# A change to a kernel

A Trainium2 kernel in raw Bass for eight cores. Each change is traced through the code before it is run; then its result is given, and at the end why.

## The inputs

From the reference program:

~~~python
kernel_name = 'mk_sandwich_d2_jaxref_1024_3e81e3'
~~~

The reference program's inputs, by name, type and shape, before any split over the cores:

~~~text
L0_attn_x: float32 [8, 4096, 1024]
L0_attn_gamma: float32 [1024]
L0_attn_w_qkv: float32 [3072, 1024]
L0_attn_w_out: float32 [1024, 1024]
L0_ffn_rhs: float32 [1024, 1024]
L1_attn_gamma: float32 [1024]
L1_attn_w_qkv: float32 [3072, 1024]
L1_attn_w_out: float32 [1024, 1024]
L1_ffn_qweights: int32 [6, 1024, 1024]
L1_ffn_scales: float32 [6, 1024, 64]
L1_ffn_biases: float32 [6, 1024]
L1_ffn_lora_a: float32 [6, 32, 1024]
L1_ffn_lora_b: float32 [6, 1024, 32]
L1_ffn_ln_gamma: float32 [3, 1024]
L1_ffn_ln_beta: float32 [3, 1024]
~~~

## The kernel

This version passes the check below. Parts that the changes do not touch are left out, as marked.

~~~python
import numpy as np
import ml_dtypes
import concourse.bass as bass
import concourse.mybir as mybir
from concourse.bass_utils import run_bass_kernel_spmd
F32 = mybir.dt.float32
BF16 = mybir.dt.bfloat16
I32 = mybir.dt.int32
AF = mybir.ActivationFunctionType
ALU = mybir.AluOpType
AX = mybir.AxisListType
BF = ml_dtypes.bfloat16
SEQ = 4096
D = 1024
NT = SEQ // 128
# ... lines 16 to 18 left out
NF = D // 128
SCALE_ATTN = float(DH) ** -0.5
C1 = float(np.sqrt(128.0))
MAGIC = 12582912.0
# ... lines 23 to 25 left out
class Prog:
# ... lines 27 to 55 left out
        self.dc = 0
# ... lines 57 to 62 left out
    def c(self, name):
        return self.counts.get(name, 0)
    def add(self, eng, fn, waits=(), inc=None, dma=False, chain=True):
        amt = 16 if dma else 1
        incs = inc if isinstance(inc, (list, tuple)) else ([inc] if inc else [])
        out = []
        for s in incs:
            self.sem(s)
            self.counts[s] += amt
            out.append((s, amt))
        ws = [(s, v) for (s, v) in waits if s is not None and v > 0]
        for s, _ in ws:
            self.sem(s)
        self.steps.append((eng, fn, ws, out[:1], dma, chain))
        for extra in out[1:]:
            self.steps.append((eng, _nop, [], [extra], False, True))
        return self.counts[incs[0]] if incs else 0
    def barrier(self):
        ws = [(s, self.c(s)) for s in self.counts if self.c(s) > 0]
        for eng in self.ENGINES:
            self.add(eng, _nop, waits=ws)
    def emit(self):
        steps = self.steps
        with self.nc.Block() as block:
            for eng_name in self.ENGINES:
                def mk(name):
                    def f(eng):
                        hw = {}
                        own = {}
                        for (e, fn, waits, incs, dma, chain) in steps:
# ... lines 93 to 100 left out
                            for (s, v) in waits:
# ... lines 102 to 116 left out
class Mem:
    def __init__(self, nc):
# ... lines 119 to 130 left out
        self.epscol = A("epscol", [128, 1], F32)
        self.eps11 = A("eps11", [1, 1], F32)
        self.cols = A("cols", [128, 16], F32)
# ... lines 134 to 174 left out
        self.qT = A("qT", [128, 8, 512], BF16, alias="xnT", sub=8192)
# ... lines 176 to 188 left out
        self.ps2 = [nc.alloc_psum_tensor(f"pp{i}", [128, 1024], F32) for i in range(4)]
        self.pf = [self.ps2[i // 2][:, i % 2 * 512:(i % 2 + 1) * 512] for i in range(6)]
        self.pb32 = [self.ps2[3][:, i * 512:(i + 1) * 512] for i in range(2)]
        self.pb = [b.bitcast(BF16).rearrange("p (a b) -> p a b", b=128) for b in self.pb32]
    def _at(self, name, shape, dtype, alias=None, sub=0):
        esize = {F32: 4, BF16: 2, I32: 4}[dtype]
        nbytes = int(np.prod(shape[1:])) * esize
# ... lines 196 to 203 left out
def col(M, i):
    return M.cols[:, i:i + 1]
def col2(M, i):
    return M.cols2[:, i:i + 1]
def emit_consts(p, M, io):
    nc = p.nc
    idb = nc.inline_tensor(np.eye(128, dtype=BF), "identb_c")
    p.add("sync", lambda e: e.dma_start(out=M.ident_bf[:], in_=idb.ap()),
          inc="dc", dma=True)
    p.add("vector", lambda e: e.memset(M.ones_col[:], 1.0), inc="vc")
    p.add("vector", lambda e: e.memset(M.onesK1[:], 1.0), inc="vc")
    p.add("vector", lambda e: e.memset(M.ones128[:], 1.0), inc="vc")
    p.add("vector", lambda e: e.memset(M.epscol[:], 1e-5), inc="vc")
    p.add("vector", lambda e: e.memset(M.eps11[:], 1e-5), inc="vc")
    for key, dst in (("gcols", M.gcol), ("lgcols", M.lgcol), ("lbcols", M.lbcol),
                     ("bcols", M.bcol)):
        if key in io:
            p.add("sync", lambda e, ap=io[key], dst=dst: e.dma_start(out=dst[:], in_=ap),
                  inc="dc", dma=True)
    p.dc = p.c("dc")
    p.vc = p.c("vc")
def engine_queues(p):
    def PE(fn, *waits, inc=False):
        p.add("tensor", fn, waits=[w for w in waits if w], inc="mm" if inc else None)
        return ("mm", p.c("mm"))
    def DV(fn, *waits):
        return ("ve", p.add("vector", fn, waits=[w for w in waits if w], inc="ve"))
    def AC(fn, *waits):
        return ("ae", p.add("scalar", fn, waits=[w for w in waits if w], inc="ae", chain=False))
    def GP(fn, *waits):
        return ("ge", p.add("gpsimd", fn, waits=[w for w in waits if w], inc="ge"))
    def DMA(out, in_, sem, *waits):
        v = p.add("sync", lambda e: e.dma_start(out=out, in_=in_),
                  waits=[w for w in waits if w], inc=sem, dma=True, chain=False)
        return (sem, v)
    return PE, DV, AC, GP, DMA
def rsqrt_eps(DV, var, y, vh, t, *waits):
    DV(lambda e: e.tensor_scalar(vh, var, 1e-5, -0.5, ALU.add, ALU.mult), *waits)
    DV(lambda e: e.tensor_scalar(y.bitcast(I32), vh.bitcast(I32), -0.5, 519526879.0,
                                 ALU.mult, ALU.add))
    for _ in range(3):
# ... lines 245 to 250 stand in the diff
        self.end = nc.sbuf_top
        self.at = {}
        def put(name, shape, dt, at=None):
            nonlocal off
            size = int(np.prod(shape[1:])) * {F32: 4, BF16: 2, I32: 4}[dt]
            o = off if at is None else at
            t = nc.alloc_sbuf_tensor_at("s_" + name, shape, dt, offset=o)
            if at is None:
                off += (size + 31) & ~31
            assert o + size <= self.end, (name, o + size, self.end)
            self.at[name] = o
            return t, o
        self.kT, okT = put("kT", [128, 8, 4096], BF16)
        self.v, ov = put("v", [128, 32, 1024], BF16)
        self.bst, _ = put("bst", [128, 2, 2, 6], F32)
        self.mv, _ = put("mv", [128, 2, 2], F32)
        self.r8, _ = put("r8", [128, 4], F32)
        self.y8, _ = put("y8", [128, 4], F32)
        self.t8, _ = put("t8", [128, 4], F32)
        self.cf, _ = put("cf", [128, 2, 2], F32)
        self.kmax, _ = put("kmax", [128, 8, 8], F32)
        self.qmax, _ = put("qmax", [128, 8, 8], F32)
# ... lines 273 to 278 stand in the diff
        self.xnT, oxn = put("xnT", [128, 2, 8, 512], BF16)
        self.qst, oq = put("qst", [128, 8, 512], BF16)
        self.x, ox = put("x", [128, 3, 1024], F32)
        self.prep, opr = put("prep", [128, 2, 1024], BF16)
        self.sq, _ = put("sq", [128, 4, 512], BF16)
        self.wst = [put(f"wst{i}", [128, 1024], F32,
                        at=ov + 61440 - 4096 * i if i < 12 else okT + (i - 12) * 8192 + 4096)[0]
                    for i in range(20)]
        self.wo = self.wq
        self.wost = [put(f"wost{i}", [128, 1024], F32, at=(owk if i < 4 else owv) + i % 4 * 4096)[0]
                     for i in range(8)]
# ... lines 290 to 300 stand in the diff
    PE, DV, AC, GP, DMA = engine_queues(p)
    def rsqrt(v, y, t, n):
        v, y, t = v[:, 0:n], y[:, 0:n], t[:, 0:n]
        DV(lambda e: e.tensor_scalar(t.bitcast(I32), v.bitcast(I32), 1, None,
                                     ALU.logical_shift_right))
        DV(lambda e: e.tensor_scalar(y.bitcast(I32), t.bitcast(I32), -1.0, 1597463007.0,
                                     ALU.mult, ALU.add))
        for _ in range(3):
            DV(lambda e: e.tensor_mul(t, y, y))
            DV(lambda e: e.tensor_mul(t, t, v))
            DV(lambda e: e.tensor_scalar(t, t, -0.5, 1.5, ALU.mult, ALU.add))
            tok = DV(lambda e: e.tensor_mul(y, y, t))
        return tok
    pf = [t[:] for t in M.pf]
    DV(lambda e: e.memset(S.sel[:, 0, :], 1.0 / 32.0))
    sel_ok = DV(lambda e: e.memset(S.sel[:, 1, :], 1.0 / 128.0))
    gq_ok = DV(lambda e: e.tensor_scalar(S.gq[:], gc, SCALE_ATTN, None, ALU.mult), ("dc", p.dc))
    x_free = [None, None, None]
    x_in = {}
    def load_x(t):
        b = t % 3
        x_in[t] = DMA(S.x[:, b, :], x_src[t * 128:(t + 1) * 128, :], f"sx{b}", x_free[b])
# ... lines 323 to 326 left out
    def prep_stats(t0):
        for i in (0, 1):
            xs = S.x[:, (t0 + i) % 3, :]
            for hf in (0, 1):
                DV(lambda e, xs=xs, i=i, hf=hf: e.bn_stats(
                    S.bst[:, i, hf, :], xs[:, hf * 512:(hf + 1) * 512]), x_in[t0 + i])
            DV(lambda e, i=i: e.bn_aggr(S.mv[:, i, :], S.bst[:, i, :, :]))
        r8, y8, cf = S.r8, S.y8, S.cf
        DV(lambda e: e.tensor_scalar(r8[:, 0:2], S.mv[:, :, 1], 1e-5, None, ALU.add))
        DV(lambda e: e.tensor_copy(r8[:, 2:4], S.mv[:, :, 1]))
# ... lines 337 to 339 left out
        DV(lambda e: e.tensor_scalar(r8[:, 2:4], r8[:, 2:4], 32.0, 1e-12, ALU.mult, ALU.max))
        DV(lambda e: e.reciprocal(r8[:, 0:2], r8[:, 2:4]))
        DV(lambda e: e.tensor_mul(r8[:, 0:2], r8[:, 0:2], y8[:, 0:2]))
        DV(lambda e: e.tensor_scalar(cf[:, :, 1], r8[:, 0:2], 32.0, None, ALU.mult))
        for i in (0, 1):
            t, b = t0 + i, (t0 + i) % 3
            tok = DV(lambda e, i=i, b=b: e.tensor_scalar(
                S.prep[:, i, :], S.x[:, b, :], S.mv[:, i, 0:1], cf[:, i, 1:2],
                ALU.subtract, ALU.mult), prep_free[i])
            x_free[b] = tok
            applied[t] = tok
            if t + 3 < NT:
                load_x(t + 3)
    xn_ready = {}
    def transposes(t):
        C, i, s = t // 4, t % 2, (t // 4) % 2
        for j in range(NF):
            tok = PE(lambda e, j=j, i=i: e.transpose(
                M.pb[i][:, j, :], S.prep[:, i, j * 128:(j + 1) * 128], M.ident_bf[:]),
                *((applied[t], pb_free[i], ("dc", p.dc)) if j == 0 else ()), inc=(j == NF - 1))
        prep_free[i] = tok
        ev = DV(lambda e, t=t, i=i, s=s: e.tensor_copy(
            S.xnT[:, s, :, (t % 4) * 128:(t % 4 + 1) * 128], M.pb[i][:]), tok, xnT_free[s])
# ... lines 363 to 367 left out
    def load_w(m, off, tiles, *waits):
        for fi in tiles:
            w_in[m, fi] = DMA(stage(m, fi)[:], wqkvT[fi * 128:(fi + 1) * 128, off:off + D],
                              f"sw{m}{fi}", *waits)
    def cast_w(m, wb, g, engines):
        toks = {}
        for fi in range(NF):
            src, eng = stage(m, fi), engines[fi % len(engines)]
            if eng == "v":
                toks["v"] = DV(lambda e, fi=fi, src=src: e.tensor_scalar(
                    wb[:, fi, :], src[:], g[:, fi:fi + 1], None, ALU.mult), w_in[m, fi], gq_ok)
# ... lines 379 to 412 left out
    for C in range(NQ):
        s = C % 2
        xr = xn_ready.get(C)
        xn = made[C] if made else S.xnT[:, s]
        sq_tok = {}
        qe = None
        def norm(i):
            nonlocal nn
            b = nn % 2
            mv = PE(lambda e, i=i, b=b: e.matmul(pf[4 + b], M.ones128[:], S.sq[:, i % 4, :],
# ... lines 423 to 485 left out
    A_mm = tok
    sq_done = sq_tok[15]
    for C in range(1, NQ):
        DV(lambda e, C=C: e.tensor_max(S.kmax[:, :, C], S.kmax[:, :, C], S.kmax[:, :, C - 1]))
# ... lines 490 to 493 left out
    q_free = [A_mm, A_mm]
# ... lines 495 to 500 left out
    for fi in range(NF):
        for hf in (0, 1):
# ... lines 503 to 505 left out
        wo_ok = DV(lambda e, fi=fi: e.tensor_scalar(
# ... lines 507 to 511 left out
    st = {"rs": nrm_free[0], "misc": nrm_free[1]}
# ... lines 513 to 536 left out
    def emit_exp(i):
        qt, h, pr = steps[i]
        b, w, sl = i % 2, width(qt, pr), i % 4
        tok = AC(lambda e, b=b, w=w, sl=sl, h=h, qt=qt: e.activation(
            S.probs[:, sl, 0:w], PS[b][:, 0:w], AF.Exp, bias=S.negM[:, h, qt:qt + 1], scale=1.0),
            s_tok[i], negM_ok, probs_free[sl])
        s_free[b] = (tok,)
        if pr >= 2 * qt:
            step = 512 if pr == 2 * qt else 256
            view = S.probs[:, sl, 0:2 * step].rearrange("p (a b) -> p a b", b=step)[:, :, 0:128]
            tok = GP(lambda e, view=view: e.affine_select(
                view, view, [[0, 2], [1, 128]], ALU.is_ge, 0.0, base=0, channel_multiplier=-1), tok)
        return tok
    def emit_AV(i, ready):
# ... lines 551 to 553 left out
        for k, (kc, q0, c0) in enumerate(pieces(qt, pr)):
            first, last = (pr == 0 and k == 0), (pr == n - 1 and k == 1)
            tok = PE(lambda e, kc=kc, q0=q0, c0=c0, sl=sl, h=h, po=po, first=first, last=last: e.matmul(
                po[:, q0:512], S.v[:, kc, h * 128:(h + 1) * 128], S.probs[:, sl, c0:c0 + 512 - q0],
                start=first, stop=last, skip_group_check=True),
                *((ready, v_last, po_free[h % 2]) if k == 0 else ()), inc=last)
        return tok
    def emit_RS(i, toks):
        qt, h, pr = steps[i]
        for k, (kc, q0, c0) in enumerate(pieces(qt, pr - 1) + pieces(qt, pr)):
            sl = (i - 1 + k // 2) % 4
            if qt == 0:
                out, ones = RS[:, q0:512], M.ones128[:]
                first = k == 0
            else:
                out, ones = RS[32 * k:32 * k + 32, q0:512], M.ones128[:, 0:32]
                first = pr == 1
            tok = PE(lambda e, out=out, ones=ones, sl=sl, c0=c0, q0=q0, first=first, pr=pr, qt=qt: e.matmul(
                out, ones, S.probs[:, sl, c0:c0 + 512 - q0], start=first,
                stop=(pr == 2 * qt + 1), skip_group_check=True),
                *((st["rs"], *toks) if k == 0 else ()), inc=(k == 3))
        probs_free[(i - 1) % 4] = probs_free[i % 4] = tok
        return tok
    def head_end(qt, h, av, rs):
        k = h % 2
        hi, lo = S.hi[:, k, :], S.lo[:, k, :]
        DV(lambda e: e.tensor_copy(hi, RS), rs, hl_free[k], wo_ok)
        d = DV(lambda e: e.tensor_sub(lo, RS, hi))
        st["rs"] = d
        def later():
            w = S.sel[:, 1 if qt == 0 else 0, :]
            PE(lambda e: e.matmul(MISC, w, hi, start=True, stop=False, skip_group_check=True),
               d, st["misc"], sel_ok)
            t = PE(lambda e: e.matmul(MISC, w, lo, start=False, stop=True, skip_group_check=True),
                   inc=True)
            hl_free[k] = t
            r = DV(lambda e: e.reciprocal(S.rcp[:, k, :], MISC), t)
            st["misc"] = r
# ... lines 592 to 594 left out
            st["feat", qt] = f
        return later
    xb_in, xb_free = {}, [A_mm, A_mm, A_mm]
    x_free_A = list(x_free)
    def load_xb(t):
        b = t % 3
        xb_in[t] = DMA(S.x[:, b, :], x_src[t * 128:(t + 1) * 128, :], f"sx{b}", xb_free[b], x_free_A[b])
    for t in range(3):
        load_xb(t)
    def out_group(qt, n):
        tt, hf = n // 2, n % 2
        t, ys = qt * 4 + tt, tt % 2
        for fi in range(NF):
            tok = PE(lambda e, fi=fi, tt=tt, hf=hf: e.matmul(
                MISC, S.feat[:, qt % 2, fi, tt * 128:(tt + 1) * 128],
                S.wo[:, fi, hf * 512:(hf + 1) * 512], start=(fi == 0), stop=(fi == NF - 1),
                skip_group_check=True),
                *((st["feat", qt], st["misc"], wo_ok) if fi == 0 else ()), inc=(fi == NF - 1))
        feat_free[qt % 2] = tok
        DV(lambda e: e.bn_stats(S.bst[:, 0, hf, :], MISC), tok)
        st["misc"] = DV(lambda e: e.tensor_copy(S.y[:, ys, hf * 512:(hf + 1) * 512], MISC), y_free[ys])
        if hf == 1:
            DV(lambda e: e.bn_aggr(S.mv[:, 0, :], S.bst[:, 0, :, :]))
            DV(lambda e: e.tensor_scalar(S.r8[:, 0:1], S.mv[:, 0, 1:2], 1e-5, None, ALU.add))
            rsqrt(S.r8, S.y8, S.t8, 1)
            b = t % 3
            r = DV(lambda e: e.scalar_tensor_tensor(
                S.x[:, b, :], S.y[:, ys, :], S.y8[:, 0:1], S.x[:, b, :], ALU.mult, ALU.add), xb_in[t])
            y_free[ys] = r
            xb_free[b] = DMA(x_dst[t * 128:(t + 1) * 128, :], S.x[:, b, :], f"so{b}", r)
# ... lines 625 to 630 stand in the diff
    todo = []
    out_q = []
    for i in range(N):
        qt, h, pr = steps[i]
        ready[i] = emit_exp(i)
        if i + 2 < N:
            emit_S(i + 2)
        if pr == 0 and h == 0:
            if qt > 0 and qt + 1 < NQ:
                q_free[(qt + 1) % 2] = last_S[qt - 1]
                load_q(qt + 1)
        av = emit_AV(i, ready[i])
        if pr % 2 == 1:
            rs = emit_RS(i, [ready[i - 1], ready[i]])
        if pr == 2 * qt + 1:
            todo.append((i + 2, head_end(qt, h, av, rs)))
        while todo and todo[0][0] <= i:
# ... lines 648 to 653 stand in the diff
    for _, f in todo:
        f()
    for n in range(8):
        out_group(NQ - 1, n)
class MidMem:
    def __init__(self, nc, S):
# ... lines 660 to 667 stand in the diff
        small = k + 63488
        def col(name, shape, dt=F32):
            nonlocal small
            t = put(name, shape, dt, small)
            small += (int(np.prod(shape[1:])) * 4 + 31) & ~31
            assert small <= k + 65536
            return t
        self.bst, self.bs2 = col("bst", [128, 2, 6]), col("bs2", [128, 2, 6])
        self.mv, self.mv2 = col("mv", [128, 2, 2]), col("mv2", [128, 2, 2])
        self.amax, self.sd, self.rstd = [col(n, [128, 2]) for n in ("amax", "sd", "rstd")]
        self.ls, self.inv, self.eps = col("ls", [128, 2]), col("inv", [128, 2]), col("eps", [128, 3, 2])
        self.sum, self.ssq = col("sum", [128, 2, 2]), col("ssq", [128, 2])
        self.m1, self.v1, self.s1 = [col(n, [128, 2]) for n in ("m1", "v1", "s1")]
# ... lines 681 to 707 stand in the diff
    w_in = {}
    def load_w(n):
        m, fi = wlist[n]
        off = (D, 0, 2 * D)[m]
        w_in[n] = DMA(S.x[:, n % 3, :], wqkvT[fi * 128:(fi + 1) * 128, off:off + D], f"sx{n % 3}",
                      F["st"][n % 3])
    def cast_w(n):
        m, fi = wlist[n]
        wb, g = ((S.wk, gc), (S.wq, S.gq[:]), (S.wv, gc))[m]
        F["st"][n % 3] = GP(lambda e: e.tensor_scalar(
            wb[:, fi, :], S.x[:, n % 3, :], g[:, fi:fi + 1], 0.0, ALU.mult, ALU.add),
# ... lines 719 to 751 stand in the diff
            for hf in (0, 1):
                DV(lambda e, t=t, hf=hf: e.bn_stats(Z.bst[:, hf, :], X(t)[:, hf * 512:hf * 512 + 512]),
# ... lines 754 to 769 stand in the diff
        DV(lambda e: e.reciprocal(Z.ls[:], Z.ls[:]))
        DV(lambda e: e.scalar_tensor_tensor(Z.inv[:], Z.ls[:], -1.0, Z.rstd[:], ALU.mult, ALU.mult))
        rdy["p2"] = DV(lambda e: e.scalar_tensor_tensor(Z.eps[:, n % 3, :], Z.ls[:], 1e-5, Z.ls[:],
                                                        ALU.mult, ALU.mult))
# ... lines 774 to 815 stand in the diff
            a = rdy["z"] = AC(lambda e, i=i: e.activation(
                Z.y[:, i, :], Z.y[:, i, :], AF.Identity, bias=Z.nb1[:, i:i + 1],
# ... lines 818 to 825 stand in the diff
                DV(lambda e, t=t, hf=hf: e.bn_stats(Z.bs2[:, hf, :], X(t)[:, hf * 512:hf * 512 + 512]),
# ... lines 827 to 834 stand in the diff
        DV(lambda e: e.scalar_tensor_tensor(Z.cf[:], Z.l2[:], 32.0, Z.sve[:], ALU.mult, ALU.mult),
           rdy.get("xn"))
        d = rdy["l1"] = DV(lambda e: e.scalar_tensor_tensor(Z.nb[:], Z.mv2[:, :, 0], -1.0, Z.cf[:],
# ... lines 838 to 889 stand in the diff
                nw += 1
    return Z.xn
class FfnMem:
    def __init__(self, nc, base):
        off = (base + 31) & ~31
        end = nc.sbuf_top
        def put(name, shape, dt, at=None):
            nonlocal off
            size = int(np.prod(shape[1:])) * {F32: 4, BF16: 2, I32: 4}[dt]
            o = off if at is None else at
            t = nc.alloc_sbuf_tensor_at("f_" + name, shape, dt, offset=o)
            if at is None:
                off += (size + 31) & ~31
            assert o + size <= end, (name, o + size, end)
            return t, o
# ... lines 905 to 908 left out
        self.bb = [put(f"bb{i}", [128, 1024], F32, at=yg[2 + i // 2][1] + i % 2 * 4096)[0]
                   for i in range(3)]
        self.xp, _ = put("xp", [128, 2, 1024], F32)
        self.prep, _ = put("prep", [128, 2, 1024], BF16)
        self.r, _ = put("r", [128, 2, 512], F32)
        self.u, _ = put("u", [128, 2, 512], BF16)
        self.sq, _ = put("sq", [128, 5, 512], BF16)
        self.qi, oqi = put("qi", [128, 2, 1024], I32)
        self.qf, _ = put("qf", [128, 2, 1024], F32, at=oqi)
        self.yf, _ = put("yf", [128, 2, 1024], F32, at=oqi)
        self.sc, osc = put("sc", [128, 2, 1024], F32)
        self.h.append(put("h5", [128, 8, 512], BF16, at=osc)[0])
        self.la, ola = put("la", [32, 2, 1024], BF16)
        self.lb, _ = put("lb", [32, 2, 1024], BF16)
        self.xf, _ = put("xf", [128, 2, 1024], F32, at=ola)
        self.laf, olf = put("laf", [32, 1024], F32)
        self.b5f, _ = put("b5f", [64, 1024], F32, at=olf)
        self.b5, _ = put("b5", [64, 1024], BF16)
        self.s32, _ = put("s32", [64, 128], BF16)
        self.bst, _ = put("bst", [128, 2, 6], F32)
        self.bsp, _ = put("bsp", [128, 2, 6], F32)
        self.mv, _ = put("mv", [128, 2], F32)
        self.cf, _ = put("cf", [128, 2, 4], F32)
        self.rr, _ = put("rr", [128, 2, 4], F32)
        self.ws, _ = put("ws", [128, 2], F32)
        self.bc, _ = put("bc", [128, 3, 8], F32)
        self.neg1, _ = put("neg1", [128, 1], F32)
def emit_f1(p, M, F, io):
    qwT, scT, laN, lbT = io["qwT"], io["scT"], io["laN"], io["lbT"]
    brow, x_src, x_dst = io["brow"], io["x_src"], io["x_dst"]
    PE, DV, AC, GP, DMA = engine_queues(p)
    pf = M.pf
    ident = M.ident_bf[:]
    LORA, ST, TR = M.ps2[2], M.pb32[1], M.pb[0]
    S = {"h_free": [None] * 6, "prep_free": [None] * 2, "xp_free": [None] * 2, "tr_free": None,
         "q_free": [None] * 2, "s_free": [None] * 2, "l_free": [None] * 2, "lora_free": None,
# ... lines 945 to 951 left out
    def load_xp(t):
        b = t % 2
        xp_in[t] = DMA(F.xp[:, b, :], x_src[t * 128:(t + 1) * 128, :], f"fx{b}", S["xp_free"][b])
    def pro_stats(t):
        b = t % 2
        xs, cf = F.xp[:, b, :], F.cf[:, b, :]
        for hf in (0, 1):
            DV(lambda e, hf=hf: e.bn_stats(F.bsp[:, hf, :], xs[:, hf * 512:(hf + 1) * 512]),
               xp_in[t])
        DV(lambda e: e.bn_aggr(F.mv[:], F.bsp[:]))
        rsqrt_eps(DV, F.mv[:, 1:2], cf[:, 0:1], cf[:, 2:3], cf[:, 3:4], S["prep_free"][b])
        d = DV(lambda e: e.scalar_tensor_tensor(cf[:, 1:2], F.mv[:, 0:1], -1.0, cf[:, 0:1],
                                                ALU.mult, ALU.mult))
        prepped[t] = S["xp_free"][b] = AC(lambda e: e.activation(
            F.prep[:, b, :], xs, AF.Identity, bias=cf[:, 1:2], scale=cf[:, 0:1]), d)
        if t + 2 < NT:
            load_xp(t + 2)
    def pro_transpose(t):
        g, b = t // 4, t % 2
        for j in range(NF):
            tok = PE(lambda e, j=j: e.transpose(TR[:, j, :], F.prep[:, b, j * 128:(j + 1) * 128],
                                                ident),
                     *((prepped[t], S["tr_free"], ("dc", p.dc)) if j == 0 else ()),
                     inc=(j == NF - 1))
        S["prep_free"][b] = tok
        hb = h_buf[g]
        free = S["h_free"][hb] if g > 5 else (S["s_free"][0] if g == 5 else None)
# ... lines 979 to 993 left out
    def prep_w(i, j):
# ... lines 995 to 997 left out
        a = AC(lambda e: e.activation(qf, F.qi[:, s, :], AF.Identity, bias=F.neg1[:],
                                      scale=1.0 / 7.5), d1, neg1_ok)
        g = S["s_free"][s] = GP(lambda e: e.tensor_mul(qf, qf, F.sc[:, s, :]), a, d2)
        for hf in (0, 1):
# ... lines 1002 to 1037 left out
    def Y1(g, blk, hook):
        i, hb, yb = 2 * blk, h_buf[g], g % 4
        sqt = []
        for oc in range(NF):
            b = bank()
            for j in range(NF):
                tok = PE(lambda e, j=j, oc=oc, b=b: e.matmul(
# ... lines 1045 to 1047 left out
                    inc=(j == NF - 1))
# ... lines 1049 to 1060 left out
        rs = F.r[:, k, :]
# ... lines 1062 to 1067 left out
        def act(ocs):
            for oc in ocs:
# ... lines 1070 to 1073 left out
                g_ready[g] = S["u_free"][n] = AC(lambda e, oc=oc, n=n: e.activation(
                    F.yg[yb][:, oc, :], F.u[:, n, :], AF.Gelu, bias=M.lbcol[:, blk, oc:oc + 1],
                    scale=M.lgcol[:, blk, oc:oc + 1]), d, ("dc", p.dc))
# ... lines 1077 to 1079 left out
    def Y2(g, blk, hook):
        i, hb, yb = 2 * blk + 1, h_buf[g], g % 4
        for oc in range(NF):
            b = bank()
            for j in range(NF):
                tok = PE(lambda e, j=j, oc=oc, b=b: e.matmul(
# ... lines 1086 to 1088 left out
                    inc=(j == NF - 1))
# ... lines 1090 to 1099 left out
    def Y2_last(g, hook):
        hb, yb = h_buf[g], g % 4
        def tile(tt):
            t, k = g * 4 + tt, tt % 2
            cols = slice(tt * 128, (tt + 1) * 128)
# ... lines 1105 to 1123 left out
            rr = F.rr[:, k, :]
# ... lines 1125 to 1128 left out
            for hf, b in enumerate(bs):
                a = S["m_free"][b] = AC(lambda e, b=b, hf=hf: e.activation(
                    F.yf[:, k, hf * 512:(hf + 1) * 512], pf[b], AF.Identity, bias=rr[:, 1:2],
                    scale=rr[:, 0:1]), d, S["yf_free"][k], S["q_free"][0], S["q_free"][1])
# ... lines 1133 to 1150 left out
    first = [(f, t) for t in range(16) for f in (pro_stats, pro_transpose)]
# ... lines 1152 to 1158 left out
    for i in range(3):
        DV(lambda e, i=i: e.reduce_sum(F.ws[:, 0:1], F.bb[i][:], axis=AX.X), bb_in[i])
        DV(lambda e: e.tensor_scalar(F.ws[:, 1:2], F.ws[:, 0:1], 1.0 / D, None, ALU.mult))
        bc_ok = DV(lambda e, i=i: e.tensor_scalar(F.bc[:, i, :], M.bcol[:, 2 * i, :], F.ws[:, 1:2],
                                                  None, ALU.subtract), ("dc", p.dc))
    def pro(t):
        return [lambda: pro_stats(t), lambda: pro_transpose(t)]
    plan = {u: {oc: [] for oc in range(NF)} for u in range(48)}
    for n, (f, t) in enumerate(first):
        plan[n // 8][n % 8].append(lambda f=f, t=t: f(t))
    for n in range(40):
        plan[n // 2][(2, 7)[n % 2]].append(lambda: next(ws_))
# ... lines 1171 to 1183 left out
    def b5_prep():
        nonlocal b5_ok
        d = DMA(F.b5f[:], brow[5:6, :].broadcast_to([64, D]), "fla", S["laf_free"])
# ... lines 1187 to 1193 left out
    for batch in range(2):
        gs = [batch * 4 + k for k in range(4)]
        for blk in range(3):
            for kind in (1, 2):
                for g in gs:
# ... lines 1199 to 1203 left out
                    if kind == 1:
# ... lines 1205 to 1211 left out
def _new_prog():
# ... lines 1213 to 1215 left out
    M = Mem(nc)
    return nc, p, M
def _finish(p):
    p.add("sync", _nop, waits=[(s, p.c(s)) for s in ("do0", "do1")])
    p.emit()
def build_fused_program():
    nc, p, M = _new_prog()
    S = AttnMem(nc, M._offsets["sqjunk"])
    x = nc.dram_tensor("x", [SEQ, D], F32, kind="ExternalInput").ap()
    out = nc.dram_tensor("out", [SEQ, D], F32, kind="ExternalOutput").ap()
    xbuf = nc.dram_tensor("xbuf", [SEQ, D], F32, kind="Internal").ap()
    wqkvT0 = nc.dram_tensor("wqkvT0", [D, 3 * D], F32, kind="ExternalInput").ap()
    woutT0 = nc.dram_tensor("woutT0", [D, D], F32, kind="ExternalInput").ap()
    wqkvT1 = nc.dram_tensor("wqkvT1", [D, 3 * D], F32, kind="ExternalInput").ap()
    woutT1 = nc.dram_tensor("woutT1", [D, D], F32, kind="ExternalInput").ap()
    gcols = nc.dram_tensor("gcols", [128, 2, 8], F32, kind="ExternalInput").ap()
    rhsT = nc.dram_tensor("rhsT", [D, D], F32, kind="ExternalInput").ap()
    qwT = nc.dram_tensor("qwT", [6, D, D], I32, kind="ExternalInput").ap()
    scT = nc.dram_tensor("scT", [6, 64, D], F32, kind="ExternalInput").ap()
    laN = nc.dram_tensor("laN", [6, 32, D], F32, kind="ExternalInput").ap()
    brow = nc.dram_tensor("brow", [6, D], F32, kind="ExternalInput").ap()
    lbT = nc.dram_tensor("lbT", [6, 32, D], F32, kind="ExternalInput").ap()
# ... lines 1238 to 1252 stand in the diff
    emit_attn(p, M, S, io, 1, made)
    p.barrier()
    io = dict(base, x_src=xbuf, x_dst=out, qwT=qwT, scT=scT, laN=laN, lbT=lbT, brow=brow)
    emit_f1(p, M, FfnMem(nc, M._offsets["sqjunk"]), io)
    _finish(p)
    return nc
def _layout_weights(inputs):
    ct = np.ascontiguousarray
    d = {}
    d["wqkvT0"] = ct(inputs["L0_attn_w_qkv"].T)
    d["woutT0"] = ct(inputs["L0_attn_w_out"].T)
    d["wqkvT1"] = ct(inputs["L1_attn_w_qkv"].T)
    d["woutT1"] = ct(inputs["L1_attn_w_out"].T)
# ... lines 1266 to 1271 stand in the diff
    d["laN"] = ct(inputs["L1_ffn_lora_a"])
    d["brow"] = ct(inputs["L1_ffn_biases"])
    d["lbT"] = ct(inputs["L1_ffn_lora_b"].transpose(0, 2, 1))
    d["lgcols"] = ct(inputs["L1_ffn_ln_gamma"].reshape(3, 8, 128).transpose(2, 0, 1))
    d["lbcols"] = ct(inputs["L1_ffn_ln_beta"].reshape(3, 8, 128).transpose(2, 0, 1))
    d["bcols"] = ct(inputs["L1_ffn_biases"].reshape(6, 8, 128).transpose(2, 0, 1))
    return d
def kernel(**inputs):
    ins = {k: np.asarray(v) for k, v in inputs.items()}
    w = _layout_weights(ins)
    xs = [np.ascontiguousarray(ins["L0_attn_x"][b]) for b in range(8)]
    cores = list(range(8))
    nc = build_fused_program()
    in_maps = [dict(w, x=xs[b]) for b in range(8)]
    res = run_bass_kernel_spmd(nc, in_maps, core_ids=cores)
    return np.stack([res.results[b]["out"] for b in range(8)], axis=0)
~~~

## The check

Each version is built for the chip and then run in the instruction-level simulator with its race detector on. The run must end, and the outputs must be finite and agree with the reference within bounds. A version can fail by a data race, a semaphore race, a deadlock, NaN or inf, wrong values, a read of memory that it has not written, or a refusal by the build. The simulator fills memory that was never written with NaN and refuses most reads of bytes that still belong to an earlier tile.

## Change 1, to the kernel above

~~~diff
--- before.py
+++ after.py
@@ -245,6 +245,34 @@
         DV(lambda e: e.scalar_tensor_tensor(t, y, y, vh, ALU.mult, ALU.mult))
         tok = DV(lambda e: e.tensor_scalar(y, t, 1.5, y, ALU.add, ALU.mult))
     return tok
+def quantise_rhs(p, S, io, free):
+    rhsT, rhs, rrow, rq = io["rhsT"], io["rhs"], io["rrow"], io["rq"]
+    PE, DV, AC, GP, DMA = engine_queues(p)
+    rb_free = None
+    for o in range(NF):
+        d = DMA(S.rb[:], rhsT[o * 128:(o + 1) * 128, :], "rb", rb_free, *free)
+        yield
+        rb_free = DV(lambda e, o=o: e.tensor_reduce(S.rmx[:, o:o + 1], S.rb[:], AX.X, ALU.max,
+                                                    apply_absolute_value=True), d)
+    DV(lambda e: e.tensor_scalar(S.rsc[:], S.rmx[:], 1e-12, 1.0 / 127.0, ALU.max, ALU.mult))
+    d = DV(lambda e: e.reciprocal(S.rin[:], S.rsc[:]))
+    for k, c in ((0, S.rsc), (1, S.rin)):
+        st = ("rr", p.add("sync", lambda e, k=k, c=c: e.dma_start(
+            out=rrow[k].rearrange("(o p) -> p o", p=128), in_=c[:], allow_slow_non_contiguous=True),
+            waits=[d], inc="rr", dma=True, chain=False))
+    yield
+    ri_in = DMA(S.ri[:], rrow[1:2, :].broadcast_to([128, D]), "ri", st, *free)
+    q_free = rb_free
+    for j in range(NF):
+        for cols in (slice(0, 512), slice(512, 1024)):
+            d = DMA(S.rb[:, 0:512], rhs[j * 128:(j + 1) * 128, cols], "rb", rb_free)
+            yield
+            g = GP(lambda e, cols=cols: e.tensor_mul(S.rb[:, 0:512], S.rb[:, 0:512], S.ri[:, cols]),
+                   d, ri_in)
+            yield
+            rb_free = DV(lambda e: e.tensor_scalar(S.rq[:], S.rb[:, 0:512], MAGIC, -MAGIC, ALU.add,
+                                                   ALU.add), g, q_free)
+            q_free = DMA(rq[j][:, cols], S.rq[:], "rq", rb_free)
 class AttnMem:
     def __init__(self, nc, base):
         off = (base + 31) & ~31
@@ -273,6 +301,9 @@
         self.negM, _ = put("negM", [128, 8, 8], F32)
         self.gq, _ = put("gq", [128, 8], F32)
         self.sel, _ = put("sel", [128, 2, 128], BF16)
+        self.rmx, _ = put("rmx", [128, 8], F32)
+        self.rsc, _ = put("rsc", [128, 8], F32)
+        self.rin, _ = put("rin", [128, 8], F32)
         self.wk, owk = put("wk", [128, 8, 1024], BF16)
         self.wq, owq = put("wq", [128, 8, 1024], BF16)
         self.wv, owv = put("wv", [128, 8, 1024], BF16)
@@ -290,11 +321,14 @@
         self.q, _ = put("q", [128, 2, 8, 512], BF16, at=oxn)
         self.feat, _ = put("feat", [128, 2, 8, 512], BF16, at=owk)
         self.probs, _ = put("probs", [128, 4, 1024], BF16, at=oq)
+        self.rb, _ = put("rb", [128, 1024], F32, at=owv + 8192)
+        self.ri, _ = put("ri", [128, 1024], F32, at=owv + 12288)
+        self.rq, _ = put("rq", [128, 512], BF16, at=owv + 10240)
         self.y, _ = put("y", [128, 2, 1024], F32, at=opr)
         self.rcp, _ = put("rcp", [128, 2, 512], F32, at=owv)
         self.hi, _ = put("hi", [128, 2, 512], BF16, at=owv + 4096)
         self.lo, _ = put("lo", [128, 2, 512], BF16, at=owv + 6144)
-def emit_attn(p, M, S, io, layer, made=None):
+def emit_attn(p, M, S, io, layer, made=None, side=None):
     x_src, x_dst = io["x_src"], io["x_dst"]
     wqkvT, woutT, qspill = io["wqkvT"], io["woutT"], io["qspill"]
     gc = M.gcol[:, layer, :]
@@ -625,6 +659,7 @@
             if t + 3 < NT:
                 load_xb(t + 3)
     N = len(steps)
+    more = side(p, S, io, (A_mm, wo_ok)) if side else iter(())
     emit_S(0)
     emit_S(1)
     ready = {}
@@ -648,6 +683,8 @@
             todo.pop(0)[1]()
             if h == 0 and qt > 0 and ("feat", qt - 1) in st and not out_q and pr <= 2:
                 out_q = [(qt - 1, n) for n in range(8)]
+        if i > 150 and i % 8 == 4:
+            next(more, None)
         per = max(1, (2 * qt + 2) * H // 10)
         if out_q and (i % per == 0):
             out_group(*out_q.pop(0))
@@ -660,8 +697,8 @@
         def put(name, shape, dt, at):
             return nc.alloc_sbuf_tensor_at("m_" + name, shape, dt, offset=at)
         k = S.at["kT"]
-        self.x = put("x", [128, 8, 1024], F32, k)
-        self.d = put("d", [128, 4, 1024], F32, k + 32768)
+        self.x = put("x", [128, 10, 1024], F32, k)
+        self.d = put("d", [128, 2, 1024], F32, k + 40960)
         self.y = put("y", [128, 2, 1024], F32, k + 49152)
         self.rs = put("rs", [128, 1024], F32, k + 57344)
         self.junk = put("junk", [128, 1024], BF16, k + 61440)
@@ -681,27 +718,27 @@
         self.r1, self.nb1 = col("r1", [128, 2]), col("nb1", [128, 2])
         self.sv, self.sve, self.l2 = [col(n, [128, 2]) for n in ("sv", "sve", "l2")]
         self.cf, self.nb = col("cf", [128, 2]), col("nb", [128, 2])
-        self.rmx, self.rsc, self.rin = [col(n, [128, 8]) for n in ("rmx", "rsc", "rin")]
         self.q = put("q", [128, 4, 1024], BF16, S.at["v"])
         self.xn = [put(f"xn{C}", [128, 8, 512], BF16,
                        S.at["v"] + (C + 1) * 8192 if C < 7 else S.at["xnT"]) for C in range(NQ)]
         self.w = put("w", [128, 8, 1024], BF16, S.at["xnT"] + 8192)
         self.qT = put("qT", [128, 2, 8, 128], BF16, S.at["sq"])
 def emit_mid(p, M, S, Z, io):
-    x_src, x_dst, rhsT, wqkvT, rowrt = (io[k] for k in ("x_src", "x_dst", "rhsT", "wqkvT", "rowrt"))
+    x_src, x_dst, wqkvT = io["x_src"], io["x_dst"], io["wqkvT"]
     PE, DV, AC, GP, DMA = engine_queues(p)
     ident = M.ident_bf[:]
-    TRQ, TRX = M.pb[0], M.pb[1]
+    TRQ = M.pb
+    TRX = [b.bitcast(BF16).rearrange("p (a b) -> p a b", b=128) for b in M.pf[4:6]]
     NB = NT // 2
-    F = {"x": [None] * 8, "xs": [None] * 8, "d": [None] * 4, "q": [None] * 4, "y": [None] * 2,
-         "qT": [None] * 2, "trq": None, "trx": None, "ps": [None] * 3, "prep": [None] * 2,
-         "st": [None] * 3, "np": 0}
+    F = {"x": [None] * 10, "xs": [None] * 10, "d": [None] * 2, "q": [None] * 4, "y": [None] * 2,
+         "qT": [None] * 2, "trq": [None] * 2, "trx": [None] * 2, "ps": [None] * 2,
+         "prep": [None] * 2, "st": [None] * 3}
     x_in, d_tok, q_tok, qT_tok, y_tok, x2_tok, xn_tok, rdy = {}, {}, {}, {}, {}, {}, {}, {}
     def X(t):
-        return Z.x[:, t % 8, :]
+        return Z.x[:, t % 10, :]
     def load_x(t):
-        x_in[t] = DMA(X(t), x_src[t * 128:(t + 1) * 128, :], f"mx{t % 8}", F["x"][t % 8],
-                      F["xs"][t % 8])
+        x_in[t] = DMA(X(t), x_src[t * 128:(t + 1) * 128, :], f"mx{t % 10}", F["x"][t % 10],
+                      F["xs"][t % 10])
     gc = M.gcol[:, 1, :]
     gq_ok = DV(lambda e: e.tensor_scalar(S.gq[:], gc, SCALE_ATTN, None, ALU.mult), ("dc", p.dc))
     wlist = [(m, fi) for m in range(3) for fi in range(NF)]
@@ -719,33 +756,6 @@
             w_in[n], gq_ok)
         if n + 3 < 24:
             load_w(n + 3)
-    def rhs_tile(o):
-        b, s = 4 + o % 4, o % 4
-        xt, qs = Z.x[:, b, :], Z.q[:, s, :]
-        rin = DMA(xt, rhsT[o * 128:(o + 1) * 128, :], f"mx{b}", F["x"][b])
-        def first():
-            DV(lambda e: e.tensor_reduce(Z.rmx[:, o:o + 1], xt, AX.X, ALU.max,
-                                         apply_absolute_value=True), rin)
-            DV(lambda e: e.tensor_scalar(Z.rsc[:, o:o + 1], Z.rmx[:, o:o + 1], 1e-12, 1.0 / 127.0,
-                                         ALU.max, ALU.mult))
-            DV(lambda e: e.reciprocal(Z.rin[:, o:o + 1], Z.rsc[:, o:o + 1]))
-            r = DV(lambda e: e.tensor_scalar(xt, xt, Z.rin[:, o:o + 1], MAGIC, ALU.mult, ALU.add))
-            F["x"][b] = a = AC(lambda e: e.activation(qs, xt, AF.Copy, bias=-MAGIC), r, F["q"][s])
-            tr = (TRQ, TRX)[o % 2]
-            key = ("trq", "trx")[o % 2]
-            for j in range(NF):
-                t = PE(lambda e, j=j: e.transpose(tr[:, j, :], qs[:, j * 128:(j + 1) * 128], ident),
-                       *((a, F[key], ("dc", p.dc)) if j == 0 else ()), inc=(j == NF - 1))
-            F["q"][s] = t
-            F[key] = AC(lambda e: e.activation(Z.w[:, :, o * 128:(o + 1) * 128], tr, AF.Copy), t)
-            rdy["w"] = F[key]
-        return first
-    def rhs_rows():
-        st = ("mr", p.add("sync", lambda e: e.dma_start(
-            out=rowrt[0:8, 0:128].rearrange("o p -> p o"), in_=Z.rsc[:],
-            allow_slow_non_contiguous=True), waits=[("ve", p.c("ve"))], inc="mr", dma=True, chain=False))
-        rdy["rs"] = DMA(Z.rs[:].rearrange("p (o c) -> p o c", c=128),
-                        rowrt[0:8, 0:128].unsqueeze(0).broadcast_to([128, 8, 128]), "mr", st)
     def P1(n):
         for i in (0, 1):
             t = 2 * n + i
@@ -754,16 +764,17 @@
                    x_in[t])
             a = DV(lambda e, i=i: e.bn_aggr(Z.mv[:, i, :], Z.bst[:]), rdy.get("d1"))
             d_tok[t] = AC(lambda e, t=t, i=i: e.activation(
-                Z.d[:, t % 4, :], X(t), AF.Identity, bias=Z.mv[:, i, 0:1], scale=-1.0),
-                a, F["d"][t % 4])
+                Z.d[:, t % 2, :], X(t), AF.Identity, bias=Z.mv[:, i, 0:1], scale=-1.0),
+                a, F["d"][t % 2])
         rdy["sd"] = AC(lambda e: e.activation(Z.sd[:], Z.mv[:, :, 1], AF.Sqrt, bias=M.epscol[:]),
                        a, rdy.get("p2"), ("vc", p.vc))
         rdy["d1"] = rdy["sd"]
     def P2(n):
         for i in (0, 1):
             t = 2 * n + i
-            DV(lambda e, t=t, i=i: e.tensor_reduce(Z.amax[:, i:i + 1], Z.d[:, t % 4, :], AX.X, ALU.max,
+            DV(lambda e, t=t, i=i: e.tensor_reduce(Z.amax[:, i:i + 1], Z.d[:, t % 2, :], AX.X, ALU.max,
                                                    apply_absolute_value=True), d_tok[t])
+    def P3(n):
         DV(lambda e: e.reciprocal(Z.rstd[:], Z.sd[:]), rdy["sd"])
         DV(lambda e: e.tensor_mul(Z.ls[:], Z.amax[:], Z.rstd[:]))
         DV(lambda e: e.tensor_scalar(Z.ls[:], Z.ls[:], 1e-12, 1.0 / 127.0, ALU.max, ALU.mult))
@@ -774,42 +785,45 @@
         for i in (0, 1):
             t = 2 * n + i
             r = DV(lambda e, t=t, i=i: e.tensor_scalar(
-                Z.d[:, t % 4, :], Z.d[:, t % 4, :], Z.inv[:, i:i + 1], MAGIC, ALU.mult, ALU.add))
-            q_tok[t] = F["d"][t % 4] = AC(lambda e, t=t: e.activation(
-                Z.q[:, t % 4, :], Z.d[:, t % 4, :], AF.Copy, bias=-MAGIC), r, F["q"][t % 4])
+                Z.d[:, t % 2, :], Z.d[:, t % 2, :], Z.inv[:, i:i + 1], MAGIC, ALU.mult, ALU.add))
+            q_tok[t] = F["d"][t % 2] = AC(lambda e, t=t: e.activation(
+                Z.q[:, t % 4, :], Z.d[:, t % 2, :], AF.Copy, bias=-MAGIC), r, F["q"][t % 4])
     def Q(t):
+        i = t % 2
         for j in range(NF):
-            tok = PE(lambda e, j=j: e.transpose(TRQ[:, j, :], Z.q[:, t % 4, j * 128:(j + 1) * 128],
+            tok = PE(lambda e, j=j: e.transpose(TRQ[i][:, j, :], Z.q[:, t % 4, j * 128:(j + 1) * 128],
                                                 ident),
-                     *((q_tok[t], F["trq"], ("dc", p.dc)) if j == 0 else ()), inc=(j == NF - 1))
+                     *((q_tok[t], F["trq"][i], ("dc", p.dc)) if j == 0 else ()), inc=(j == NF - 1))
         F["q"][t % 4] = tok
-        qT_tok[t] = F["trq"] = DV(lambda e: e.tensor_copy(Z.qT[:, t % 2, :, :], TRQ), tok,
-                                  F["qT"][t % 2])
+        qT_tok[t] = F["trq"][i] = DV(lambda e: e.tensor_copy(Z.qT[:, i, :, :], TRQ[i]), tok,
+                                     F["qT"][i])
+    g_tok = {}
     def G(t):
-        b = F["np"] % 3
-        F["np"] += 1
-        ps, i = M.ps2[b], t % 2
+        i = t % 2
         for hf in (0, 1):
             for j in range(NF):
                 tok = PE(lambda e, j=j, hf=hf: e.matmul(
-                    ps[:, hf * 512:(hf + 1) * 512], Z.qT[:, i, j, :],
+                    M.ps2[i][:, hf * 512:(hf + 1) * 512], Z.qT[:, i, j, :],
                     Z.w[:, j, hf * 512:(hf + 1) * 512], start=(j == 0), stop=(j == NF - 1)),
-                    *((qT_tok[t], rdy["w"], F["ps"][b]) if j == 0 else ()), inc=(j == NF - 1))
-        F["qT"][i] = tok
-        y = F["ps"][b] = DV(lambda e: e.scalar_tensor_tensor(
-            Z.y[:, i, :], ps[:], 1.0, Z.rs[:], ALU.mult, ALU.mult, accum_out=Z.sum[:, 0, i:i + 1]),
-            tok, rdy["rs"], F["y"][i], rdy.get("e1"))
-        y_tok[t] = AC(lambda e: e.activation(Z.junk[:], Z.y[:, i, :], AF.Square,
-                                             accum_out=Z.ssq[:, i:i + 1]), y, rdy.get("e1"), rdy.get("jk"))
-        rdy["jk"] = y_tok[t]
-    def E(n):
+                    *((qT_tok[t], w_ok, F["ps"][i]) if j == 0 else ()), inc=(j == NF - 1))
+        F["qT"][i] = g_tok[t] = tok
+    def Y(t):
+        i = t % 2
+        y = F["ps"][i] = DV(lambda e: e.scalar_tensor_tensor(
+            Z.y[:, i, :], M.ps2[i][:], 1.0, Z.rs[:], ALU.mult, ALU.mult,
+            accum_out=Z.sum[:, 0, i:i + 1]), g_tok[t], rs_ok, F["y"][i])
+        y_tok[t] = rdy["jk"] = AC(lambda e: e.activation(
+            Z.junk[:], Z.y[:, i, :], AF.Square, accum_out=Z.ssq[:, i:i + 1]), y, rdy.get("e1"),
+            rdy.get("jk"))
+    def E1(n):
         DV(lambda e: e.tensor_scalar(Z.m1[:], Z.sum[:, 0, :], 1.0 / D, None, ALU.mult))
         DV(lambda e: e.tensor_mul(Z.v1[:], Z.m1[:], Z.m1[:]))
         DV(lambda e: e.scalar_tensor_tensor(Z.v1[:], Z.ssq[:], 1.0 / D, Z.v1[:], ALU.mult,
                                             ALU.subtract), y_tok[2 * n + 1])
         d = rdy["e1"] = DV(lambda e: e.tensor_add(Z.v1[:], Z.v1[:], Z.eps[:, n % 3, :]))
-        a = AC(lambda e: e.activation(Z.s1[:], Z.v1[:], AF.Sqrt), d)
-        DV(lambda e: e.reciprocal(Z.r1[:], Z.s1[:]), a, rdy.get("z"))
+        rdy["s1"] = AC(lambda e: e.activation(Z.s1[:], Z.v1[:], AF.Sqrt), d)
+    def E2(n):
+        DV(lambda e: e.reciprocal(Z.r1[:], Z.s1[:]), rdy["s1"], rdy.get("z"))
         d = DV(lambda e: e.scalar_tensor_tensor(Z.nb1[:], Z.m1[:], -1.0, Z.r1[:], ALU.mult, ALU.mult))
         for i in (0, 1):
             t = 2 * n + i
@@ -818,8 +832,8 @@
                 scale=Z.r1[:, i:i + 1]), d)
             x2_tok[t] = F["y"][i] = GP(lambda e, t=t, i=i: e.tensor_add(X(t), X(t), Z.y[:, i, :]),
                                        a, d_tok[t])
-            F["xs"][t % 8] = DMA(x_dst[t * 128:(t + 1) * 128, :], X(t), f"mo{t % 8}", x2_tok[t])
-    def L(n):
+            F["xs"][t % 10] = DMA(x_dst[t * 128:(t + 1) * 128, :], X(t), f"mo{t % 10}", x2_tok[t])
+    def L1(n):
         for i in (0, 1):
             t = 2 * n + i
             for hf in (0, 1):
@@ -827,8 +841,9 @@
                    x2_tok[t])
             d = DV(lambda e, i=i: e.bn_aggr(Z.mv2[:, i, :], Z.bs2[:]), rdy.get("sv"))
         AC(lambda e: e.activation(Z.sv[:], Z.mv2[:, :, 1], AF.Sqrt), d, rdy.get("l1"))
-        a = rdy["sv"] = AC(lambda e: e.activation(Z.sve[:], Z.mv2[:, :, 1], AF.Sqrt, bias=M.epscol[:]))
-        DV(lambda e: e.reciprocal(Z.sve[:], Z.sve[:]), a)
+        rdy["sv"] = AC(lambda e: e.activation(Z.sve[:], Z.mv2[:, :, 1], AF.Sqrt, bias=M.epscol[:]))
+    def L2(n):
+        DV(lambda e: e.reciprocal(Z.sve[:], Z.sve[:]), rdy["sv"])
         DV(lambda e: e.tensor_mul(Z.l2[:], Z.sv[:], Z.sve[:]))
         rdy["l1"] = DV(lambda e: e.tensor_scalar(Z.l2[:], Z.l2[:], 32.0, 1e-12, ALU.mult, ALU.max))
         DV(lambda e: e.reciprocal(Z.l2[:], Z.l2[:]))
@@ -838,52 +853,56 @@
                                                             ALU.mult, ALU.mult))
         for i in (0, 1):
             t = 2 * n + i
-            xn_tok[t] = F["x"][t % 8] = rdy["xn"] = AC(lambda e, t=t, i=i: e.activation(
+            xn_tok[t] = F["x"][t % 10] = rdy["xn"] = AC(lambda e, t=t, i=i: e.activation(
                 S.prep[:, i, :], X(t), AF.Identity, bias=Z.nb[:, i:i + 1], scale=Z.cf[:, i:i + 1]),
                 d, F["prep"][i])
-            if t + 8 < NT:
-                load_x(t + 8)
+            if t + 10 < NT:
+                load_x(t + 10)
     def T(t):
+        i = t % 2
         for j in range(NF):
-            tok = PE(lambda e, j=j: e.transpose(TRX[:, j, :], S.prep[:, t % 2, j * 128:(j + 1) * 128],
+            tok = PE(lambda e, j=j: e.transpose(TRX[i][:, j, :], S.prep[:, i, j * 128:(j + 1) * 128],
                                                 ident),
-                     *((xn_tok[t], F["trx"], ("dc", p.dc)) if j == 0 else ()), inc=(j == NF - 1))
-        F["prep"][t % 2] = tok
-        F["trx"] = AC(lambda e: e.activation(
-            Z.xn[t // 4][:, :, t % 4 * 128:(t % 4 + 1) * 128], TRX, AF.Copy), tok)
+                     *((xn_tok[t], F["trx"][i], ("dc", p.dc)) if j == 0 else ()), inc=(j == NF - 1))
+        F["prep"][i] = tok
+        F["trx"][i] = AC(lambda e: e.activation(
+            Z.xn[t // 4][:, :, t % 4 * 128:(t % 4 + 1) * 128], TRX[i], AF.Copy), tok)
     for t in range(4):
         load_x(t)
-    todo = [rhs_tile(o) for o in range(4)]
-    P1(0)
-    for o in range(4):
-        todo[o]()
-    todo = [rhs_tile(o) for o in range(4, 8)]
+    w_ok = DMA(Z.w[:], io["rq"].rearrange("j p o -> p j o"), "mw")
+    rs_ok = DMA(Z.rs[:], io["rrow"][0:1, :].broadcast_to([128, D]), "mr")
+    for t in range(4, 10):
+        load_x(t)
     for n in range(3):
         load_w(n)
-    for o in range(4):
-        todo[o]()
-    P2(0)
-    rhs_rows()
-    for t in range(4, 8):
-        load_x(t)
     nw = 0
-    for n in range(1, NB + 3):
+    for n in range(NB + 3):
+        e, g, l = n - 2, n - 1, n - 3
+        if 0 <= e < NB:
+            E1(e)
         if n < NB:
             P1(n)
-        if 0 <= n - 1 < NB:
-            Q(2 * n - 2)
-            Q(2 * n - 1)
-            G(2 * n - 2)
-        if 0 <= n - 2 < NB:
-            L(n - 2)
+        if 0 <= e < NB:
+            E2(e)
+        if 0 <= g < NB:
+            Q(2 * g)
+            Q(2 * g + 1)
+            G(2 * g)
+            G(2 * g + 1)
+        if 0 <= l < NB:
+            L1(l)
         if n < NB:
             P2(n)
-        if 0 <= n - 1 < NB:
-            G(2 * n - 1)
-            E(n - 1)
-        if 0 <= n - 2 < NB:
-            T(2 * n - 4)
-            T(2 * n - 3)
+        if 0 <= l < NB:
+            L2(l)
+        if n < NB:
+            P3(n)
+        if 0 <= g < NB:
+            Y(2 * g)
+            Y(2 * g + 1)
+        if 0 <= l < NB:
+            T(2 * l)
+            T(2 * l + 1)
         for _ in range(2):
             if nw < 24:
                 cast_w(nw)
@@ -1238,15 +1257,17 @@
     lgcols = nc.dram_tensor("lgcols", [128, 3, 8], F32, kind="ExternalInput").ap()
     lbcols = nc.dram_tensor("lbcols", [128, 3, 8], F32, kind="ExternalInput").ap()
     bcols = nc.dram_tensor("bcols", [128, 6, 8], F32, kind="ExternalInput").ap()
-    rowrt = nc.dram_tensor("rowrt", [8, 512], F32, kind="Internal").ap()
+    rrow = nc.dram_tensor("rrow", [2, D], F32, kind="Internal").ap()
+    rq = nc.dram_tensor("rq", [8, 128, D], BF16, kind="Internal").ap()
+    rhs = nc.dram_tensor("rhs", [D, D], F32, kind="ExternalInput").ap()
     qspill = nc.dram_tensor("qspill", [NQ, 128, H, 512], BF16, kind="Internal").ap()
     base = {"gcols": gcols, "lgcols": lgcols, "lbcols": lbcols, "bcols": bcols,
-            "rowrt": rowrt, "qspill": qspill}
+            "rrow": rrow, "rq": rq, "qspill": qspill}
     emit_consts(p, M, base)
-    io = dict(base, x_src=x, x_dst=xbuf, wqkvT=wqkvT0, woutT=woutT0)
-    emit_attn(p, M, S, io, 0)
+    io = dict(base, x_src=x, x_dst=xbuf, wqkvT=wqkvT0, woutT=woutT0, rhsT=rhsT, rhs=rhs)
+    emit_attn(p, M, S, io, 0, side=quantise_rhs)
     p.barrier()
-    io = dict(base, x_src=xbuf, x_dst=xbuf, rhsT=rhsT, wqkvT=wqkvT1)
+    io = dict(base, x_src=xbuf, x_dst=xbuf, wqkvT=wqkvT1)
     made = emit_mid(p, M, S, MidMem(nc, S), io)
     p.barrier()
     io = dict(base, x_src=xbuf, x_dst=xbuf, wqkvT=wqkvT1, woutT=woutT1)
@@ -1266,6 +1287,7 @@
     g0 = ct(inputs["L0_attn_gamma"].reshape(8, 128).T)
     g1 = ct(inputs["L1_attn_gamma"].reshape(8, 128).T)
     d["gcols"] = ct(np.stack([g0, g1], axis=1))
+    d["rhs"] = ct(inputs["L0_ffn_rhs"])
     d["rhsT"] = ct(inputs["L0_ffn_rhs"].T)
     d["qwT"] = ct(inputs["L1_ffn_qweights"].transpose(0, 2, 1))
     d["scT"] = ct(inputs["L1_ffn_scales"].transpose(0, 2, 1))
~~~

### Trace

1. The diff, hunk by hunk:
- `quantise_rhs` is a generator using `S.rb`, `S.ri`, `S.rq`, `S.rmx`, `S.rsc`, `S.rin`, semaphores rb, rr, ri, rq, and DRAM `rrow`, `rq`.
- `AttnMem` gains three 32-byte tiles, plus `rb`, `ri`, `rq` inside the wv bytes.
- `emit_attn` gets `side` and a `next(more, None)` at `i > 150 and i % 8 == 4`.
- `MidMem`: x goes from 8 to 10 slots, d from 4 to 2; rmx, rsc, rin leave.
- `emit_mid`: `rhs_tile` and `rhs_rows` go; TRQ and TRX get two banks each; ps has two pairs; P2, G, E and L are split; the loop is rescheduled.
- Program: `rowrt` becomes `rrow`, with `rq` and `rhs` added; the host supplies `d["rhs"]`.

2. Does the generator finish? A (qt, h) pair ends at `pr == 2 * qt + 1`, so it has 2qt+2 steps. With 8 heads and 8 query tiles, N = 8·(2+4+…+16) = 576. Calls fall at i = 156, 164, …, 572, which is 53. The yields are 8 + 1 + 16·2 = 41, so call 42 emits the last DMA. `rq` is fully emitted, with 11 calls spare.

3. Byte overlap in wv. rcp holds +0..4096, hi +4096..6144, lo +6144..8192. rb is +8192..12288, rq +10240..11264, ri +12288..16384. rq overlies only the upper half of rb. After the eighth reduction only `S.rb[:, 0:512]` is used, ending at +10240. rq's first write is on the vector queue after that reduction, and `q_free` starts as its token. The older owners are the wv weights and wost4 to wost7. The rb loads and the ri load carry `*free` = (A_mm, wo_ok). Some lines around the wo casts are left out, but the printed `wo_ok` is a vector cast reassigned per fi, so its last value follows the earlier casts on that queue.

4. Can rb be overwritten early? Each phase-one load waits `rb_free`, the preceding reduction. In phase two the load waits the previous `tensor_scalar`, the GpSimd multiply waits `d` and `ri_in`, and the vector op waits `g` and `q_free`. For j=0 the second column half reloads rb after the first half's vector read; rq is rewritten only after its 16-count DMA. One rb DMA is in flight at a time.

5. Semaphore rr carries two DMAs at once. The Trainium skill's DMA page warns that two in-flight DMAs sharing a semaphore can let an intermediate wait pass early. Here the only wait is on `st` from the last trip, 32, the sum of both full increments. No wait on 16 exists. It closes for `rrow[1]`; `rrow[0]` is read only after the barrier.

6. Do the numbers mean the same? `rhsT` row o gives the scale of column o; element o·128+p of rrow matches `rearrange("(o p) -> p o")`. `ri[:, cols]` multiplies columns of rhs. `rq.rearrange("j p o -> p j o")` puts rhs[j·128+p, o] at w[p, j, o], the layout the removed transposes made. Adding then subtracting MAGIC rounds in fp32, the Vector engine's internal format; results up to 127 fit bf16. `d["rhs"]` is supplied.

7. Space. AttnMem's printed packed tiles total 226848 bytes before and 226944 after. `Mem`'s base and the value of `sbuf_top` are left out, so 96 bytes against the limit cannot be closed exactly. MidMem: 10·4096 = 40960, where d starts; d ends at 49152, where y starts.

8. The barrier between attention and mid waits every nonzero semaphore, rq and rr included, on every engine. So `w_ok` and `rs_ok` read finished DRAM, and mid's PSUM reuse starts clean. G waits `w_ok`, Y waits `rs_ok`.

9. Mid loop by hand. n=0: P1(0), P2(0), P3(0). n=1: Q(0), Q(1), G(0), G(1), Y(0), Y(1). n=2: E1(0) then E2(0). n=3: L1(0), L2(0), T(0), T(1), and loads of t=10, 11, first needed by P1(5). n=17: e=15, l=14. n=18: l=15, the last. Every token is created before its use.

10. Are two d slots enough? P1(n) writes slot i after `F["d"][t % 2]`, the scalar read producing q for t-2, which itself followed both vector uses. The slot is free.

11. X slots: load_x(t+10) waits the normalising scalar read and the store in `F["xs"]`. Earlier readers precede these: `x2_tok` waits `d_tok`, and L1's statistics precede L2. Store and reload touch different rows of xbuf.

12. PSUM. ps2[0], ps2[1] are G's four banks, ps2[2] holds TRX's two, ps2[3] TRQ's two, one bank per 8×128 bf16 set. G(t) waits Y(t-2); Q and T wait the evacuation of t-2 from the same bank. The two sides of each bank are ordered.

13. Small tiles, scalar queue unchained.
- ssq: Square waits `e1`, and E1(n-2) precedes Y at n.
- v1: the scalar Sqrt reads it; E2's `rdy["s1"]` puts the vector queue behind that read before the next E1.
- r1 and nb1 wait `z`.
- sd waits `p2`, set in P3(n-1), before P1(n).
- sv and sve wait `l1`; the second follows the first in ScalarE's strict FIFO, as the skill states.
- eps: at n, E1 reads slot (n-2)%3 before P3 writes n%3; the slots differ.
- y: Y(t) waits GpSimd's `x2_tok` of t-2, emitted in the same iteration's E2.

14. Deadlock? All waits name earlier steps in program order and each queue runs in that order, so no cycle forms; a blocked rb load on sync waits only on earlier work. Deferred lambdas: o, k, c, cols are bound as defaults or held by call arguments, and the outer loop variables e, g, l are not captured.

15. Weighing. The riskiest new access is the rb load over wost bytes during attention, closed by `*free` with `wo_ok` and `A_mm`. The remaining doubt is 96 bytes of space and the hidden cast lines. The forecast is a pass.

Verdict before the run: it passes the check (chance of passing: 79 in 100).

### Result

The version passed the check. It also gave the right result on a Trainium2 chip.

## Why change 1 passed

A near version failed with a data race:

~~~text
RaceCondition: Single-core race (core 0)
WRITE(s_y_166) without proper synchronization with prior op READ(s_rq_165) that updates rq1 to 16, but this WRITE only waited on rq1 >= 0. The prior op is SDMA packets on HWDGE queue of SP (qSPDynamicHW) engines 0,1,2,3,4,5,6,7,8,9,10,11,12,13,14,15 (#135 on engine 0).
Prior Instruction I-404 :  SP DMACopy wait:S[ve]>=1289 out=[dt.bfloat16@rq_set+131072:[[1024, 128], [1, 1024]]] in=[dt.bfloat16@s_rq_165_set+1024:[[2048, 128], [1, 1024]]] queue=qSPDynamicHW mode=Copy oob_is_err=True cce_op=AluOpType.bypass single_packet=False ant_dge_precooked=True  update:S[rq1]+=16
[cut]
~~~

From that version to this one:

~~~diff
--- before.py
+++ after.py
@@ -263,13 +263,15 @@
     yield
     ri_in = DMA(S.ri[:], rrow[1:2, :].broadcast_to([128, D]), "ri", st, *free)
-    q_free = [None, None]
+    q_free = rb_free
     for j in range(NF):
-        d = DMA(S.rb[:], rhs[j * 128:(j + 1) * 128, :], "rb", rb_free)
-        yield
-        g = GP(lambda e: e.tensor_mul(S.rb[:], S.rb[:], S.ri[:]), d, ri_in)
-        yield
-        r = rb_free = DV(lambda e, j=j: e.tensor_scalar(
-            S.rq[:, j % 2, :], S.rb[:], MAGIC, -MAGIC, ALU.add, ALU.add), g, q_free[j % 2], *free)
-        q_free[j % 2] = DMA(rq[j], S.rq[:, j % 2, :], f"rq{j % 2}", r)
+        for cols in (slice(0, 512), slice(512, 1024)):
+            d = DMA(S.rb[:, 0:512], rhs[j * 128:(j + 1) * 128, cols], "rb", rb_free)
+            yield
+            g = GP(lambda e, cols=cols: e.tensor_mul(S.rb[:, 0:512], S.rb[:, 0:512], S.ri[:, cols]),
+                   d, ri_in)
+            yield
+            rb_free = DV(lambda e: e.tensor_scalar(S.rq[:], S.rb[:, 0:512], MAGIC, -MAGIC, ALU.add,
+                                                   ALU.add), g, q_free)
+            q_free = DMA(rq[j][:, cols], S.rq[:], "rq", rb_free)
 class AttnMem:
     def __init__(self, nc, base):
@@ -310,5 +312,5 @@
         self.x, ox = put("x", [128, 3, 1024], F32)
         self.prep, opr = put("prep", [128, 2, 1024], BF16)
-        self.sq, osq = put("sq", [128, 4, 512], BF16)
+        self.sq, _ = put("sq", [128, 4, 512], BF16)
         self.wst = [put(f"wst{i}", [128, 1024], F32,
                         at=ov + 61440 - 4096 * i if i < 12 else okT + (i - 12) * 8192 + 4096)[0]
@@ -322,5 +324,5 @@
         self.rb, _ = put("rb", [128, 1024], F32, at=owv + 8192)
         self.ri, _ = put("ri", [128, 1024], F32, at=owv + 12288)
-        self.rq, _ = put("rq", [128, 2, 1024], BF16, at=osq)
+        self.rq, _ = put("rq", [128, 512], BF16, at=owv + 10240)
         self.y, _ = put("y", [128, 2, 1024], F32, at=opr)
         self.rcp, _ = put("rcp", [128, 2, 512], F32, at=owv)
~~~

The change could most easily have broken in the choice of bytes for `S.rq`. The near version placed it `at=osq`. `sq` follows `prep`, whose 4096 bytes start at `opr`, and `y` is put `at=opr` with 8192 bytes, so it spans both. `rq`'s 4096 bytes were exactly `S.y[:, 1, :]`.

`out_group` writes `y` inside the attention loop and after it, waiting on `tok` and `y_free` but never on an rq semaphore. That matches the message: a WRITE of `s_y_166` that waited only on `rq1 >= 0`, against I-404, the store out of `s_rq_165`. The writer is likely the `tensor_copy` into `S.y[:, ys, ...]`; its instruction is cut.

`at=owv + 10240` moves the tile out. It takes 1024 bytes in the upper half of `rb`, clear of `rcp`, `hi`, `lo` and `ri`. The two 512-column slices keep `rb` below +10240 in the second phase. The first `rq` write is behind the eighth reduction, the last reader of that half: it waits `g`, and the `rb` load before `g` waits that reduction through `rb_free`. Each later write waits the preceding store through `q_free`.

The deciding rule comes from the code and the message: tiles placed over the same bytes need a wait between one's DMA read on the sync queue and a compute engine's write of the other.

The trace in hindsight. The forecast was right. Step 3 decided it, by placing `rq` at +10240..11264 and noting that its first write is on the vector queue after the eighth reduction. It lists the neighbours in the wv bytes but never mentions `S.y`, the tile the near version collided with.

Three sentences are too broad. In step 3 only the eight first-phase `rb` loads and the `ri` load carry `*free`; the second-phase loads get it through `rb_free`. In step 4 the first second-phase load waits the eighth reduction, not a `tensor_scalar`. In step 5 the wait on `st` is not the only wait on rr, since the barrier of step 8 waits it too, at the same count of 32.

Step 3 rested on the left-out wo cast lines and step 7 on the left-out `Mem` base and `sbuf_top`. The pass settles both for this build: the 96 extra bytes fit, and no race was reported on the reused weight bytes.

To carry over. When a scratch tile is laid by offset over bytes used earlier, list every other tile whose byte range reaches there, including a larger one started at a neighbour's offset, and find the wait between the scratch tile's outgoing DMA and the next writer.
